# A change to a kernel

A Trainium2 kernel in raw Bass. Each change is traced through the code before it is run; then its result is given, and at the end why.

## The inputs

From the reference program:

~~~python
kernel_name = 'mk_rec_standalone_d1_rec_r8_4a066f'
_drawn_inputs = setup_inputs
def setup_inputs(seed: int=0):
    np.random.seed(seed)
    _w = jnp.asarray
    def _rec_inputs():
        import jax
        import jax.numpy as jnp
        _rk = jax.random.key(seed)
        r_x = -0.000292821 + 1.00034 * jax.random.normal(jax.random.fold_in(_rk, 1), (2048, 1024), jnp.float32)
        r_user_indices = jax.random.randint(jax.random.fold_in(_rk, 2), (2048,), 1, 9999, jnp.int32)
        r_item_indices = jax.random.randint(jax.random.fold_in(_rk, 3), (2048,), 2, 9994, jnp.int32)
        return (r_x, r_user_indices, r_item_indices)
    r_x, r_user_indices, r_item_indices = _rec_inputs()
    def _L0_rec_setup():
        import jax, jax.numpy as jnp
        import numpy as np
        IN_F = 1024
        OUT_F = 1024
        R = 16
        NUM_USERS = 1250
        NUM_ITEMS = 1250
        BATCH = 512
        SCALING = 32.0 / 16.0
        key = jax.random.key(seed)
        ks = jax.random.split(key, 9)
        return {'x': jax.random.normal(ks[0], (BATCH, IN_F), dtype=jnp.float32), 'user_indices': jax.random.randint(ks[1], (BATCH,), 0, NUM_USERS, dtype=jnp.int32), 'item_indices': jax.random.randint(ks[2], (BATCH,), 0, NUM_ITEMS, dtype=jnp.int32), 'W_base': jax.random.normal(ks[3], (OUT_F, IN_F), dtype=jnp.float32) * 0.02, 'b_base': jax.random.normal(ks[4], (OUT_F,), dtype=jnp.float32) * 0.02, 'A': jax.random.normal(ks[5], (R, IN_F), dtype=jnp.float32) * 0.02, 'B_user': jax.random.normal(ks[6], (NUM_USERS, OUT_F, R), dtype=jnp.float32) * 0.02, 'B_item': jax.random.normal(ks[7], (NUM_ITEMS, OUT_F, R), dtype=jnp.float32) * 0.02, 'W_common': jax.random.normal(ks[8], (OUT_F, R), dtype=jnp.float32) * 0.02}
    _L0_rec_all = _L0_rec_setup()
    _L0_rec_in = {k: v for k, v in _L0_rec_all.items() if k in ('W_base', 'b_base', 'A', 'B_user', 'B_item', 'W_common')}
    del _L0_rec_all
    return {'r_x': r_x, 'r_user_indices': r_user_indices, 'r_item_indices': r_item_indices, 'L0_rec_W_base': _L0_rec_in['W_base'], 'L0_rec_b_base': _L0_rec_in['b_base'], 'L0_rec_A': _L0_rec_in['A'], 'L0_rec_B_user': _L0_rec_in['B_user'], 'L0_rec_B_item': _L0_rec_in['B_item'], 'L0_rec_W_common': _L0_rec_in['W_common']}
def setup_inputs(seed=0):
    import zlib
    import numpy as np
    out = dict(_drawn_inputs(seed))
    spreads = {}
    factors = {}
    for name, (base, spread) in spreads.items():
        noise = np.random.default_rng([zlib.crc32(name.encode()), seed]).standard_normal(out[name].shape)
        drawn = base * np.exp(spread * noise) if base else spread * noise
        out[name] = jnp.asarray(drawn.astype(out[name].dtype))
    for name, factor in factors.items():
        out[name] = (out[name] * factor).astype(out[name].dtype)
    return out
~~~

## The kernel

This version passes the check below. Parts that the changes do not touch are left out, as marked.

~~~python
from contextlib import ExitStack
import concourse.bass as bass
from concourse import mybir
P = 128
BATCH, IN_F, OUT_F, R = 2048, 1024, 1024, 16
ROWS = 1250
TABLES = 2
KC = IN_F // P
BANK = 512
HALVES = OUT_F // BANK
TILES = BATCH // P
COLS = TILES * TABLES
UT = 2
UNITS = TILES // UT
US = UT * P
RING = 4
# ... lines 17 to 21 left out
SETS = 5
SINGLE = len(SINGLES)
BROUGHT = SINGLE
SETC = 7
ACC_OF = (0, 1, 2, 0, 1)
ACCS = 3
RB = 2
CHUNKS = R // RB
# ... lines 30 to 33 left out
WHO = 3
PARTS = 3
INFO = 2 * WHO + PARTS * R
MAINS = 3
BLOCKS = 8
# ... lines 39 to 47 stand in the diff
        return [(t, tab) for t in range(t0, t1)]
    ends = [max(t1 for of, t0, t1 in SINGLES if of == tab) for tab in range(TABLES)]
    return [(t, tab) for t in range(TILES) for tab in range(TABLES) if t >= ends[tab]]
BACK = cols_of(BROUGHT)
BACK_RUNS = ((0, 1), (1, len(BACK)))
FIRST_BACK = BACK[0][0]
BACK_TILES = TILES - FIRST_BACK
def brought_of(t):
# ... lines 56 to 61 stand in the diff
    return FIRST[h] if u == 0 else (h * n, (h + 1) * n)
def last_piece(u):
# ... lines 64 to 68 left out
def rec_kernel(nc, idx, x_t, w_t, a_t, bias, common_t, table, out):
    f32, f32r, i32, bf16 = mybir.dt.float32, mybir.dt.float32r, mybir.dt.int32, mybir.dt.bfloat16
    ALU, ACT, AX = mybir.AluOpType, mybir.ActivationFunctionType, mybir.AxisListType
    table_chunks = table.rearrange("n (c k) -> (n c) k", c=CHUNKS)
    ctx = ExitStack()
    with ctx:
        def sb(name, shape, dt=f32):
            return ctx.enter_context(nc.sbuf_tensor(name, shape, dt))
        def two(name, shape):
# ... lines 78 to 80 left out
            at, _ = nc.bump_sbuf(size)
# ... lines 82 to 85 left out
        def sem(name):
            return ctx.enter_context(nc.semaphore(name))
        x_raw, x_lo = two("x_lo", [P, RING, KC, US])
        w_raw, w_lo = two("w_lo", [P, KC, OUT_F])
        x_hi_raw, x_hi = two("x_hi", [P, RING, KC, US])
        acc = sb("acc", [P, ACCS, OUT_F])
        w_hi = sb("w_hi", [P, KC, OUT_F], f32r)
        sums = [acc[:, i, :] for i in ACC_OF]
        done_x = []
        for u, k0 in ((AFTER, 0), (AFTER + 1, KC // 2)):
            done_x.append(x_hi_raw[:, u % RING, :, :].rearrange("p k b -> p (k b)"))
            done_x.append(x_raw[:, u % RING, k0:KC, :].rearrange("p k b -> p (k b)"))
# ... lines 98 to 133 stand in the diff
        onehot = sb("onehot", [P, 2, SETC, P], bf16)
        fetch = sb("fetch", [P, SETS, CHUNKS], i32)
        to_row = sb("to_row", [P, SINGLE], i32)
# ... lines 137 to 143 stand in the diff
        longest = sb("longest", [P, 1])
        longest_i = sb("longest_i", [P, 1], i32)
# ... lines 146 to 150 left out
        over_fetch = sb("over_fetch", [P, TABLES, CHUNKS], i32)
        over_a = over_small[:, 128:128 + TABLES * R].rearrange("p (b r) -> p b r", r=R)
# ... lines 153 to 159 stand in the diff
        parts_ps = ps_b[:, 128 + 2 * WHO:128 + INFO].rearrange("p (h r) -> p h r", r=R)
        idx_loaded, a_loaded = sem("idx_loaded"), sem("a_loaded")
        x0_loaded = [sem(f"x0_loaded{i}") for i in range(len(FIRST))]
        x_loaded = [[sem(f"x_loaded{i}_{h}") for h in range(PIECES)] for i in range(RING)]
        w_loaded = [sem(f"w_loaded{k}") for k in range(KC)]
        w_half_loaded, x_first_hi, w_first_hi = sem("w_half_loaded"), sem("x_first_hi"), sem("w_first_hi")
        last_loaded, left_loaded = sem("last_loaded"), sem("left_loaded")
        gathered = [sem(f"gathered{i}") for i in range(SLOTS)]
        stored = [sem(f"stored{i}") for i in range(2)]
        added, set_written = sem("added"), sem("set_written")
        brought = [sem(f"brought{j}") for j in range(BACK_TILES)]
# ... lines 171 to 177 stand in the diff
        x_lo_done, w_lo_done, a_lo_done, shared_lo = sem("x_lo_done"), sem("w_lo_done"), sem("a_lo_done"), sem("shared_lo")
        common_spread, evacuated = sem("common_spread"), sem("evacuated")
        bank_a_filled, bank_a_taken = sem("bank_a_filled"), sem("bank_a_taken")
        bank_b_filled, bank_b_taken = sem("bank_b_filled"), sem("bank_b_taken")
        dve_step, in_set_ready, onehot_ready = sem("dve_step"), sem("in_set_ready"), sem("onehot_ready")
        a_split_ready, info_ready, low_ready = sem("a_split_ready"), sem("info_ready"), sem("low_ready")
        fetch_ready, back_ready = sem("fetch_ready"), sem("back_ready")
        rows_used, done_x_cleared, longest_ready = sem("rows_used"), sem("done_x_cleared"), sem("longest_ready")
        tile_done = sem("tile_done")
# ... lines 187 to 192 left out
        def turn_a(name):
            return TURNS_A.index(name)
        def turn_b(name):
            return TURNS_B.index(name)
# ... lines 197 to 201 left out
        def _(sp):
            def load_x(u, h):
                if u >= RING:
                    sp.wait_ge(tile_done, UT * (u - RING + 1))
                k0, k1 = piece_of(u, h)
                at, n = (u * KC + k0) * US, (k1 - k0) * US
                done = x0_loaded[h] if u == 0 else x_loaded[u % RING][h]
                sp.dma_start(x_piece(x_raw, u, h), x_t[:, at:at + n].rearrange("p (k b) -> p k b", b=US)).then_inc(done, 16)
            def load_w(k):
# ... lines 211 to 216 stand in the diff
            load_w(1)
            sp.dma_start(idx_i[:, :], idx).then_inc(idx_loaded, 16)
            sp.dma_start(a_raw[:, :, :], a_t).then_inc(a_loaded, 16)
# ... lines 220 to 232 left out
            for block_no, rows_of in enumerate((0, 0, 1, 1, 2, 2, 0, 1)):
                to = last_raw[block_no * R:(block_no + 1) * R, :]
# ... lines 235 to 239 left out
            for q in range(UT * HALVES):
                o = slice(q % HALVES * BANK, (q % HALVES + 1) * BANK)
                sp.dma_start(left_raw[q * LEFT:q * LEFT + R, :], common_t[:, o]).then_inc(left_loaded, 16)
                for bias_row in (BIAS_LO, BIAS_HI):
                    at = q * LEFT + bias_row
# ... lines 245 to 267 left out
        def _(pool):
# ... lines 269 to 272 left out
            pool.affine_select(out=below, in_=ones_f, compare_op=ALU.is_gt, fill=0.0, base=0,
                               pattern=[[1, P]], channel_multiplier=-1).then_inc(consts_ready, 1)
            pool.memset(table_at[:, :, 0:1], 0.0).then_inc(consts_ready, 1)
            pool.memset(table_at[:, :, 1:2], float(ROWS * CHUNKS)).then_inc(consts_ready, 1)
            pool.iota(position[:, :, :], pattern=[[0, SETS], [P, SETC]], base=0, channel_multiplier=1,
                      allow_small_or_imprecise_dtypes=True).then_inc(consts_ready, 1)
            pool.iota(who[:, :, :, 0, 0], pattern=[[0, TILES], [0, TABLES]], base=0, channel_multiplier=1,
                      allow_small_or_imprecise_dtypes=True).then_inc(who_ready, 1)
# ... lines 281 to 292 stand in the diff
            pool.memset(zero[:, :], 0.0).then_inc(cleared, 1)
            pool.wait_ge(cleared, 4)
# ... lines 295 to 375 left out
        def _(act):
            def make_x_hi(u, h):
                if u == 0:
                    act.wait_ge(x0_loaded[h], 16)
                else:
                    act.wait_ge(x_loaded[u % RING][h], 16 * (u // RING + (u % RING > 0)))
                act.activation(x_piece(x_hi, u, h), x_piece(x_raw, u, h), ACT.Copy).then_inc(x_hi_done, 1)
            def make_first_w_hi(o, loaded):
                act.wait_ge(loaded, 16)
                act.activation(w_hi[:, 0, o], w_raw[:, 0, o], ACT.Copy).then_inc(w_hi_done, 1)
            def make_w_hi(k):
# ... lines 387 to 393 stand in the diff
                act.wait_ge(a_rest_ready, u + 1)
                act.activation(a_parts[:, UT * u:UT * (u + 1), 1, :], a_rest[:, :, :], ACT.Copy).then_inc(a_part_done, 1)
            def spread_a(u):
# ... lines 397 to 399 left out
                if u >= 1:
                    act.wait_ge(bank_a_filled, turn_a(f"lt{u - 1}") + 1)
                split = a_split[:, u % 2, :, :].bitcast(f32)
# ... lines 403 to 408 stand in the diff
            def evacuate(n):
# ... lines 410 to 416 stand in the diff
                piece = done_x[n]
                act.activation(piece, zero[:, 0:1].broadcast_to([P, piece.shape[1]]), ACT.Copy).then_inc(done_x_cleared, 1)
# ... lines 419 to 423 left out
            make_x_hi(0, 1)
            make_w_hi(1)
# ... lines 426 to 432 stand in the diff
            make_x_hi(0, 4)
            make_x_hi(1, 0)
            make_x_hi(1, 1)
            make_w_hi(5)
            make_w_hi(6)
# ... lines 438 to 456 stand in the diff
            second_part(2)
# ... lines 458 to 463 stand in the diff
            second_part(3)
            spread_a(3)
            make_x_hi(4, 1)
# ... lines 467 to 472 stand in the diff
            second_part(4)
# ... lines 474 to 479 stand in the diff
            evacuate(5)
            copy_low(5)
# ... lines 482 to 487 stand in the diff
            evacuate(7)
            copy_low(6)
# ... lines 490 to 495 stand in the diff
            evacuate(9)
            clear_done_x(0)
# ... lines 498 to 504 left out
        def _(dve):
            steps = [0]
            def link(ins):
                steps[0] += 1
                ins.then_inc(dve_step, 1)
                dve.wait_ge(dve_step, steps[0])
            def make_x_lo(u, h):
                if high_pieces(u, h):
                    dve.wait_ge(x_hi_done, high_pieces(u, h))
                else:
                    dve.wait_ge(x_first_hi, 1)
                dve.tensor_tensor(x_piece(x_lo, u, h), x_piece(x_raw, u, h), x_piece(x_hi, u, h).bitcast(f32),
                                  ALU.subtract).then_inc(x_lo_done, 1)
            def make_first_w_lo(half):
                o = half_of(half)
                dve.wait_ge(w_hi_done, half + 1)
                dve.tensor_tensor(w_lo[:, 0, o], w_raw[:, 0, o], w_hi[:, 0, o].bitcast(f32),
                                  ALU.subtract).then_inc(w_lo_done, 1)
            def make_w_lo(k):
                dve.wait_ge(w_hi_done, k + 2)
                dve.tensor_tensor(w_lo[:, k, :], w_raw[:, k, :], w_hi[:, k, :].bitcast(f32),
                                  ALU.subtract).then_inc(w_lo_done, 1)
            def make_onehot(s):
# ... lines 528 to 534 stand in the diff
                dve.wait_ge(bank_b_filled, turn_b(f"rows{s}") + 1)
                n = SLOTS if s == 0 else 0
                done = dve.tensor_reduce(entry_who[:, s, :], who_ps, axis=AX.X, op=ALU.add)
                done.then_inc(bank_b_taken, 1)
                dve.wait_ge(bank_b_taken, turn_b(f"rows{s}") + 1)
# ... lines 540 to 544 left out
                dve.tensor_scalar(fetch[:, s, n:CHUNKS], chunk_no[:, n:CHUNKS], row_of, None,
                                  ALU.add).then_inc(fetch_ready, 1)
            def take_entries(s):
                dve.wait_ge(bank_b_filled, turn_b(f"ent{s}") + 1)
                dve.tensor_reduce(a_entry[:, s, :], parts_ps.rearrange("p h r -> p r h"),
# ... lines 550 to 568 stand in the diff
                    dve.wait_ge(common_spread, 2 * (u - 1))
                split = a_split[:, u % 2, :, :]
                dve.tensor_copy(split[:, :, 0:R], a_all[:, t0:t1, :]).then_inc(a_split_ready, 1)
                dve.wait_ge(a_split_ready, 2 * u + 1)
                dve.tensor_tensor(split[:, :, R:2 * R], a_all[:, t0:t1, :], split[:, :, 0:R].bitcast(f32),
                                  ALU.subtract).then_inc(a_split_ready, 1)
                dve.wait_ge(a_split_ready, 2 * (u + 1))
                split = split.bitcast(f32)
                def both(mask, n):
                    mask = mask[:, t0 * TABLES:t1 * TABLES].rearrange("p (t b) -> p t b", b=TABLES)
                    return mask.unsqueeze(3).broadcast_to([P, UT, TABLES, n])
                dve.wait_ge(a_part_done, 2 * u + 1)
                dve.tensor_tensor(a_rest[:, :, :], a_all[:, t0:t1, :], a_parts[:, t0:t1, 0, :],
                                  ALU.subtract).then_inc(a_rest_ready, 1)
                if u >= 1:
                    dve.wait_ge(bank_a_filled, turn_a(f"lt{u - 1}") + 1)
                dve.tensor_tensor(low[:, :, 0:4 * R].rearrange("p t (b r) -> p t b r", b=TABLES),
                                  split.unsqueeze(2).broadcast_to([P, UT, TABLES, 2 * R]),
                                  both(last_mask, 2 * R), ALU.mult).then_inc(low_ready, 1)
                dve.tensor_tensor(low[:, :, 6 * R:8 * R].rearrange("p t (b r) -> p t b r", b=TABLES),
                                  split[:, :, 0:R].unsqueeze(2).broadcast_to([P, UT, TABLES, R]),
                                  both(last_mask, R), ALU.mult).then_inc(low_ready, 1)
                dve.wait_ge(a_rest_ready, u + 1)
                dve.wait_ge(a_part_done, 2 * (u + 1))
# ... lines 593 to 599 stand in the diff
                    return dve.tensor_scalar(to, rows_r, a_r, None, ALU.mult)
                return dve.scalar_tensor_tensor(to, rows_r, a_r, to, ALU.mult, ALU.add)
            def row_products(s, chunks):
                to = sums[s]
                for c in chunks:
                    n = s * CHUNKS + c
                    if c == 0 and s >= ACCS:
                        dve.wait_ge(added, 16 * (s - ACCS + 1))
                    dve.wait_ge(gathered[n % SLOTS], 16 * (n // SLOTS + 1))
                    for j in range(RB):
                        r = c * RB + j
                        ins = multiply_rows(to, rows[:, n % SLOTS, j * OUT_F:(j + 1) * OUT_F], a_entry[:, s, r:r + 1], r == 0)
                        if j < RB - 1:
                            link(ins)
                    ins.then_inc(rows_used, 1)
                    dve.wait_ge(rows_used, n + 1)
            def sum_brought(t):
                of = brought_of(t)
# ... lines 618 to 623 stand in the diff
                dve.wait_ge(stored[t % 2], 16 * (t // 2))
                dve.tensor_tensor(out_sb[:, t % 2, o], from_psum, brought_sums[brought_of(t)[0]][:, o],
                                  ALU.add).then_inc(evacuated, 1)
            dve.wait_ge(x0_loaded[0], 16)
            dve.tensor_copy(x_piece(x_hi, 0, 0), x_piece(x_raw, 0, 0)).then_inc(x_first_hi, 1)
            dve.wait_ge(w_half_loaded, 16)
            dve.tensor_copy(w_hi[:, 0, QUARTER:BANK], w_raw[:, 0, QUARTER:BANK]).then_inc(w_first_hi, 1)
# ... lines 631 to 661 left out
            rank, in_all = rank_ps[:, :, 0:SETC], rank_ps[:, :, SETC]
# ... lines 663 to 666 left out
            dve.scalar_tensor_tensor(place[:, :, :], rank, 1.0, spare[:, :, :], ALU.add, ALU.add).then_inc(bank_b_taken, 1)
            dve.wait_ge(bank_b_taken, turn_b("rank") + 1)
            make_onehot(0)
            make_x_lo(0, 3)
# ... lines 671 to 748 stand in the diff
                sum_brought(t)
                if t < TILES - 1:
# ... lines 751 to 796 left out
        def _(pe):
            def wait_x_lo(u):
                pe.wait_ge(x_lo_done, low_pieces(u, last_piece(u)))
            def my_bank_a(name):
                if turn_a(name):
                    pe.wait_ge(bank_a_taken, turn_a(name))
            def my_bank_b(name):
                if turn_b(name):
                    pe.wait_ge(bank_b_taken, turn_b(name))
# ... lines 806 to 808 left out
            def rank_samples():
                pe.wait_ge(consts_ready, CONSTS)
                pe.wait_ge(in_set_ready, SINGLE + len(BACK_RUNS))
                for d in range(SETC, 0, -1):
                    pe.matmul(rank_ps[:, :, d:SETC + 1], ones, in_set[:, :, 0:SETC + 1 - d], start=(d == SETC),
                              stop=False, skip_group_check=True)
                pe.matmul(rank_ps[:, :, 0:SETC], below, in_set[:, :, :], start=False, stop=True,
# ... lines 816 to 826 stand in the diff
                pe.wait_ge(onehot_ready, s + 1)
                my_bank_b(f"rows{s}")
                for c, (t, tab) in enumerate(cols_of(s)):
                    done = pe.matmul(ps_b[:, 128:128 + 2 * WHO], onehot[:, s % 2, c, :],
                                     who[:, t, tab, :, :].rearrange("p w h -> p (w h)"), start=(c == 0),
                                     stop=(c == len(cols_of(s)) - 1))
                done.then_inc(bank_b_filled, 1)
            def pack_entries(s):
# ... lines 835 to 837 left out
                for c, (t, tab) in enumerate(cols_of(s)):
                    done = pe.matmul(ps_b[:, 128 + 2 * WHO:128 + INFO], onehot[:, s % 2, c, :],
# ... lines 840 to 842 left out
            def turn_low(u):
                pe.wait_ge(low_ready, 2 * (u + 1))
                pe.wait_ge(common_spread, 2 * (u + 1))
                my_bank_a(f"lt{u}")
                for j in range(UT):
                    pe.transpose(low_ps[:, j * P:(j + 1) * P], low[:, j, :], ident[:, :])
# ... lines 849 to 868 stand in the diff
                return done
            def first_tiles(k):
                h = [k0 <= k < k1 for k0, k1 in FIRST].index(True)
                o = [slice(half * BANK, (half + 1) * BANK) for half in range(HALVES)]
                x = [slice(j * P, (j + 1) * P) for j in range(UT)]
                if h:
                    pe.wait_ge(x_hi_done, high_pieces(0, h))
                else:
                    pe.wait_ge(x_first_hi, 1)
                for halves in ((0,), (1,)) if k == 0 else ((0, 1),):
                    pe.wait_ge(w_hi_done, halves[0] + 1 if k == 0 else k + 2)
                    if k == 0:
                        pe.wait_ge(w_first_hi, 1)
                    for half in halves:
                        for t in range(UT):
                            pe.matmul(main(t, half), x_hi[:, 0, k, x[t]], w_hi[:, k, o[half]], start=(k == 0), stop=False)
                    pe.wait_ge(x_lo_done, low_pieces(0, h))
                    for t in range(UT):
                        for half in halves:
                            pe.matmul(main(t, half), x_lo[:, 0, k, x[t]], w_hi[:, k, o[half]], start=False, stop=False)
                    pe.wait_ge(w_lo_done, halves[0] + 1 if k == 0 else k + 2)
                    for t in range(UT):
                        for half in halves:
                            pe.matmul(main(t, half), x_hi[:, 0, k, x[t]], w_lo[:, k, o[half]], start=False, stop=False)
            def left_of(u, starts, stop=False, tiles=range(UT)):
# ... lines 894 to 911 stand in the diff
            for k in range(3):
                first_tiles(k)
            rank_samples()
            first_tiles(3)
            first_tiles(4)
# ... lines 917 to 945 stand in the diff
            base(3, range(2, KC)).then_inc(tile_done, 1)
            for u in range(2, UNITS):
                t0, t1 = UT * u, UT * u + 1
# ... lines 949 to 952 left out
                base(t0, range(0, 1))
                if u == 2:
# ... lines 955 to 966 stand in the diff
                    pack_entries(2)
                    base(t0, range(2, 5))
                    pack_rows(3)
# ... lines 970 to 976 stand in the diff
                    base(t0, range(3, 4))
                    turn_low(6)
                    base(t0, range(4, KC)).then_inc(tile_done, 1)
                    base(t1, range(0, 1))
# ... lines 981 to 987 stand in the diff
                    pack_entries(4)
                    base(t0, range(2, KC)).then_inc(tile_done, 1)
                    base(t1, range(0, KC)).then_inc(tile_done, 1)
                elif u == 6:
                    base(t0, range(1, KC)).then_inc(tile_done, 1)
                    base(t1, range(0, KC)).then_inc(tile_done, 1)
# ... lines 994 to 1022 left out
~~~

## The check

Each version is built for the chip and then run in the instruction-level simulator with its race detector on. The run must end, and the outputs must be finite and agree with the reference within bounds. A version can fail by a data race, a semaphore race, a deadlock, NaN or inf, wrong values, a read of memory that it has not written, or a refusal by the build. The simulator fills memory that was never written with NaN and refuses most reads of bytes that still belong to an earlier tile.

## Change 1, to the kernel above

~~~diff
--- before.py
+++ after.py
@@ -39,9 +39,13 @@
 LEFT = 32
 BIAS_LO, BIAS_HI = R, R + 1
 NLT = UT * P + P
-TURNS_A = tuple(f"lt{u}" for u in range(UNITS))
-TURNS_B = ("rank", "rows0", "at0", "at1", "at2", "rows1", "ent0", "at3", "ent1", "rows2", "at4", "at5", "ent2",
-           "rows3", "at6", "ent3", "rows4", "at7", "ent4")
+SIDE = (P - 2 * R) // 2
+MAIN_F = OUT_F - SIDE
+BESIDE = R + SIDE
+TURNS_A = ("at0", "at1", "lt0", "at2", "lt1", "at3", "lt2", "lt3", "at4", "lt4", "at5", "lt5", "at6", "lt6", "at7",
+           "lt7")
+TURNS_B = ("rank", "rows0", "tu0", "tu1", "tu2", "rows1", "ent0", "tu3", "ent1", "rows2", "tu4", "tu5", "ent2",
+           "rows3", "tu6", "ent3", "rows4", "tu7", "ent4")
 def cols_of(s):
     if s < SINGLE:
         tab, t0, t1 = SINGLES[s]
@@ -56,6 +60,8 @@
     return [j for j, (of, tab) in enumerate(BACK) if of == t]
 def half_of(part):
     return slice(part * BANK, (part + 1) * BANK)
+def sides_before(n):
+    return min(n, FIRST_BACK) - UT
 QUARTER = BANK // 2
 def piece_of(u, h):
     n = KC // PIECES
@@ -98,36 +104,31 @@
         brought_sums = [piece[:, at:at + OUT_F] for piece in done_x for at in range(0, piece.shape[1], OUT_F)]
         set_sums = nc.dram_tensor("set_sums", (P, OUT_F), f32).ap()
         rows = sb("rows", [P, SLOTS, CHUNK])
-        a_hl = sb("a_hl", [P, KC, 2 * R], f32r)
+        a_w = sb("a_w", [P, KC, 2, BESIDE], f32r)
         out_sb = sb("out_sb", [P, 2, OUT_F])
         last_raw = out_sb[:, 0, :]
         left_raw = out_sb[:, 1, 0:BANK]
         last_w = sb("last_w", [P, OUT_F], f32r)
         left_w = sb("left_w", [P, BANK], f32r)
-        a_turned = sb("a_turned", [P, UT, 2 * R])
-        a_all = sb("a_all", [P, TILES, R])
+        at_sb = sb("at_sb", [P, US])
+        a_side = sb("a_side", [P, TILES, BESIDE])
+        a_all = a_side[:, :, 0:R]
         a_split = sb("a_split", [P, 2, UT, 2 * R], f32r)
         low = sb("low", [P, UT, BLOCKS * R])
         left = sb("left", [P, UT, 2, LEFT])
         low_t = sb("low_t", [P, LOW_RING, NLT], f32r)
-        idx_i = sb("idx_i", [P, COLS], i32)
         row = sb("row", [P, COLS])
-        wrap = sb("wrap", [P, COLS])
         row_at = sb("row_at", [P, COLS])
         table_at = sb("table_at", [P, TILES, TABLES])
-        in_mask = sb("in_mask", [P, COLS])
         last_mask = sb("last_mask", [P, COLS])
         in_set = sb("in_set", [P, SETS, SETC], bf16)
-        out_set = sb("out_set", [P, SETS, SETC])
-        position = sb("position", [P, SETS, SETC])
         place = sb("place", [P, SETS, SETC])
         total = sb("total", [P, SETS])
         who = sb("who", [P, TILES, TABLES, WHO, 2], bf16)
         a_parts = sb("a_parts", [P, TILES, PARTS, R], bf16)
         a_rest = sb("a_rest", [P, UT, R])
-        row_or_absent = sb("row_or_absent", [P, COLS])
         entry_who = sb("entry_who", [P, SETS, WHO])
-        count = sb("count", [P, US], bf16)
+        count = sb("count", [P, P], bf16)
         ident = sb("ident", [P, P])
         chunk_no = sb("chunk_no", [P, CHUNKS])
         minus, zero = sb("minus", [P, 1]), sb("zero", [P, 1])
@@ -137,7 +138,10 @@
         back = sb("back", [P, len(BACK)], i32)
         a_entry = sb("a_entry", [P, SETS, R])
         ones_f = rows[:, 0, 0:P]
-        spare = rows[:, 3, 0:SETS * SETC].rearrange("p (s j) -> p s j", j=SETC)
+        spare, position, out_set = [rows[:, 3, i * P:i * P + SETS * SETC].rearrange("p (s j) -> p s j", j=SETC)
+                                    for i in range(3)]
+        idx_i, wrap, in_mask, row_or_absent = [rows[:, 3, i * P:i * P + COLS] for i in range(3, 7)]
+        idx_i = idx_i.bitcast(i32)
         ones = rows[:, 2, 0:P // 2].bitcast(bf16)
         below = rows[:, 2, P // 2:P].bitcast(bf16)
         a_raw = rows[:, 1, 0:KC * R].rearrange("p (k r) -> p k r", r=R)
@@ -153,7 +157,8 @@
         main_ps = [pb(f"main_ps{i}", [P, OUT_F]) for i in range(MAINS)]
         ps_a = pb("ps_a", [P, BANK])
         ps_b = pb("ps_b", [P, BANK])
-        at_ps = ps_b[0:2 * R, 0:US]
+        at_ps = ps_a[:, 0:US]
+        turned_ps = ps_b[:, 0:US]
         low_ps = ps_a[:, 0:NLT]
         rank_ps = ps_b[:, 64:64 + SETS * (SETC + 1)].rearrange("p (s j) -> p s j", j=SETC + 1)
         who_ps = ps_b[:, 128:128 + 2 * WHO].rearrange("p (w h) -> p w h", h=2)
@@ -171,7 +176,7 @@
         ones_made, consts_ready, cleared = sem("ones_made"), sem("consts_ready"), sem("cleared")
         CONSTS = 8
         who_ready, rows_known, WHO_STEPS = sem("who_ready"), sem("rows_known"), 6
-        at_turned, a_known = sem("at_turned"), sem("a_known")
+        side_cleared, side_ready, side_added = sem("side_cleared"), sem("side_ready"), sem("side_added")
         a_part_done, a_rest_ready = sem("a_part_done"), sem("a_rest_ready")
         bf_ones_made = sem("bf_ones_made")
         x_hi_done, w_hi_done, a_hi_done, shared_hi = sem("x_hi_done"), sem("w_hi_done"), sem("a_hi_done"), sem("shared_hi")
@@ -211,6 +216,8 @@
                 sp.dma_start(w_raw[:, k, :], w_t[:, k, :]).then_inc(w_loaded[k], 16)
             def store(t):
                 sp.wait_ge(evacuated, t + 1)
+                if UT <= t < FIRST_BACK:
+                    sp.wait_ge(side_added, sides_before(t + 1))
                 sp.dma_start(out[t * P:(t + 1) * P, :], out_sb[:, t % 2, :]).then_inc(stored[t % 2], 16)
             load_x(0, 0)
             load_x(0, 1)
@@ -281,12 +288,13 @@
             pool.iota(who[:, :, :, 0, 1], pattern=[[P, TILES], [0, TABLES]], base=0, channel_multiplier=0,
                       allow_small_or_imprecise_dtypes=True).then_inc(who_ready, 1)
             pool.memset(who[:, :, :, 2, 1], 0.0).then_inc(who_ready, 1)
-            pool.iota(count[:, :], pattern=[[1, US]], base=1, channel_multiplier=0,
+            pool.iota(count[:, :], pattern=[[1, P]], base=1, channel_multiplier=0,
                       allow_small_or_imprecise_dtypes=True).then_inc(consts_ready, 1)
             pool.iota(chunk_no[:, :], pattern=[[1, CHUNKS]], base=0, channel_multiplier=0,
                       allow_small_or_imprecise_dtypes=True).then_inc(consts_ready, 1)
             pool.affine_select(out=ident[:, :], in_=ones_f, compare_op=ALU.is_equal, fill=0.0, base=0,
                                pattern=[[1, P]], channel_multiplier=-1).then_inc(consts_ready, 1)
+            pool.memset(a_w[:, :, :, R:BESIDE].bitcast(f32), 0.0).then_inc(side_cleared, 1)
             pool.memset(left_raw, 0.0).then_inc(cleared, 1)
             pool.memset(left[:, :, :, :], 0.0).then_inc(cleared, 1)
             pool.memset(minus[:, :], 0.0).then_inc(cleared, 1)
@@ -387,7 +395,7 @@
                 act.wait_ge(w_loaded[k], 16)
                 act.activation(w_hi[:, k, :], w_raw[:, k, :], ACT.Copy).then_inc(w_hi_done, 1)
             def first_part(u):
-                act.wait_ge(a_known, u + 1)
+                act.wait_ge(bank_b_taken, turn_b(f"tu{u}") + 1)
                 act.activation(a_parts[:, UT * u:UT * (u + 1), 0, :], a_all[:, UT * u:UT * (u + 1), :],
                                ACT.Copy).then_inc(a_part_done, 1)
             def second_part(u):
@@ -403,6 +411,16 @@
                 act.activation(low[:, :, 4 * R:6 * R], split, ACT.Copy).then_inc(common_spread, 1)
                 act.activation(left[:, :, :, 0:R], split[:, :, 0:R].unsqueeze(2).broadcast_to([P, UT, 2, R]),
                                ACT.Copy).then_inc(common_spread, 1)
+            def copy_at(u):
+                act.wait_ge(bank_a_filled, turn_a(f"at{u}") + 1)
+                if u:
+                    act.wait_ge(bank_b_filled, turn_b(f"tu{u - 1}") + 1)
+                act.activation(at_sb[:, :], at_ps, ACT.Copy).then_inc(bank_a_taken, 1)
+            def put_side():
+                act.wait_ge(bank_a_filled, turn_a("at0") + 1)
+                act.wait_ge(w_lo_done, KC + 1)
+                act.activation(a_w[:, :, 0, R:BESIDE], w_hi[:, :, MAIN_F:OUT_F].bitcast(f32), ACT.Copy).then_inc(side_ready, 1)
+                act.activation(a_w[:, :, 1, R:BESIDE], w_lo[:, :, MAIN_F:OUT_F].bitcast(f32), ACT.Copy).then_inc(side_ready, 1)
             def copy_low(u):
                 act.wait_ge(bank_a_filled, turn_a(f"lt{u}") + 1)
                 act.activation(low_t[:, u % LOW_RING, :], low_ps, ACT.Copy).then_inc(bank_a_taken, 1)
@@ -410,7 +428,8 @@
                 act.wait_ge(tile_done, n + 1)
                 if n >= 2:
                     act.wait_ge(stored[n % 2], 16 * (n // 2))
-                act.activation(out_sb[:, n % 2, :], main_ps[n % MAINS][:, :], ACT.Copy).then_inc(evacuated, 1)
+                c = OUT_F if n < UT else MAIN_F
+                act.activation(out_sb[:, n % 2, 0:c], main_ps[n % MAINS][:, 0:c], ACT.Copy).then_inc(evacuated, 1)
             def clear_done_x(n):
                 act.wait_ge(cleared, 4)
                 act.wait_ge(tile_done, UT * (AFTER + n // 2 + 1))
@@ -426,7 +445,7 @@
             make_x_hi(0, 2)
             make_w_hi(2)
             act.wait_ge(a_loaded, 16)
-            act.activation(a_hl[:, :, 0:R], a_raw[:, :, :], ACT.Copy, scale=2.0).then_inc(a_hi_done, 1)
+            act.activation(a_w[:, :, 0, 0:R], a_raw[:, :, :], ACT.Copy, scale=2.0).then_inc(a_hi_done, 1)
             make_w_hi(3)
             make_x_hi(0, 3)
             make_w_hi(4)
@@ -438,19 +457,23 @@
             make_x_hi(2, 0)
             make_x_hi(2, 1)
             make_w_hi(7)
+            copy_at(0)
             act.wait_ge(last_loaded, 16 * BLOCKS)
             act.activation(last_w[:, :], last_raw, ACT.Copy).then_inc(shared_hi, 1)
             act.wait_ge(left_loaded, 16 * 3 * UT * HALVES)
             act.activation(left_w[:, :], left_raw, ACT.Copy).then_inc(shared_hi, 1)
+            put_side()
             first_part(0)
             second_part(0)
             spread_a(0)
+            copy_at(1)
+            make_x_hi(3, 0)
+            copy_low(0)
             first_part(1)
-            copy_low(0)
+            make_x_hi(3, 1)
             second_part(1)
             spread_a(1)
-            make_x_hi(3, 0)
-            make_x_hi(3, 1)
+            copy_at(2)
             act.wait_ge(shared_lo, 2)
             evacuate(0)
             first_part(2)
@@ -458,6 +481,7 @@
             evacuate(1)
             copy_low(1)
             spread_a(2)
+            copy_at(3)
             copy_low(2)
             make_x_hi(4, 0)
             first_part(3)
@@ -467,6 +491,7 @@
             evacuate(2)
             copy_low(3)
             evacuate(3)
+            copy_at(4)
             make_x_hi(5, 0)
             make_x_hi(5, 1)
             first_part(4)
@@ -474,6 +499,7 @@
             spread_a(4)
             evacuate(4)
             copy_low(4)
+            copy_at(5)
             first_part(5)
             second_part(5)
             spread_a(5)
@@ -482,6 +508,7 @@
             make_x_hi(6, 0)
             make_x_hi(6, 1)
             evacuate(6)
+            copy_at(6)
             first_part(6)
             second_part(6)
             spread_a(6)
@@ -490,6 +517,7 @@
             make_x_hi(7, 0)
             make_x_hi(7, 1)
             evacuate(8)
+            copy_at(7)
             first_part(7)
             second_part(7)
             spread_a(7)
@@ -528,7 +556,7 @@
                 if s >= 2:
                     dve.wait_ge(bank_b_filled, turn_b(f"ent{s - 2}") + 1)
                 n = len(cols_of(s))
-                dve.tensor_tensor(onehot[:, s % 2, 0:n, :], count[:, 0:P].unsqueeze(1).broadcast_to([P, n, P]),
+                dve.tensor_tensor(onehot[:, s % 2, 0:n, :], count[:, :].unsqueeze(1).broadcast_to([P, n, P]),
                                   place[:, s, 0:n].unsqueeze(2).broadcast_to([P, n, P]),
                                   ALU.is_equal).then_inc(onehot_ready, 1)
             def take_rows(s):
@@ -550,19 +578,16 @@
                                   axis=AX.X, op=ALU.add).then_inc(bank_b_taken, 1)
                 dve.wait_ge(bank_b_taken, turn_b(f"ent{s}") + 1)
                 link(dve.tensor_scalar(a_entry[:, s, :], a_entry[:, s, :], entry_who[:, s, 2:3], None, ALU.mult))
-            def turn_a_values(u):
-                t0, t1 = UT * u, UT * (u + 1)
-                dve.wait_ge(bank_b_filled, turn_b(f"at{u}") + 1)
-                at = at_ps.rearrange("r (t q s) -> r t q s", t=UT, s=2 * R)
-                last = P // (2 * R) - 1
-                for q in range(last + 1):
-                    to = a_turned[q * 2 * R:(q + 1) * 2 * R, :, :]
-                    dve.transpose(out=to, in_=at[:, :, q, :]).then_inc(at_turned if q < last else bank_b_taken, 1)
-                dve.wait_ge(at_turned, last * (u + 1))
-                dve.wait_ge(bank_b_taken, turn_b(f"at{u}") + 1)
-                dve.tensor_tensor(a_all[:, t0:t1, :], a_turned[:, :, 0:R], a_turned[:, :, R:2 * R],
-                                  ALU.add).then_inc(a_known, 1)
-                dve.wait_ge(a_known, u + 1)
+            def take_turned(u):
+                dve.wait_ge(bank_b_filled, turn_b(f"tu{u}") + 1)
+                dve.tensor_reduce(a_side[:, UT * u:UT * (u + 1), :],
+                                  turned_ps.rearrange("p (t h r) -> p t r h", t=UT, h=2),
+                                  axis=AX.X, op=ALU.add).then_inc(bank_b_taken, 1)
+                dve.wait_ge(bank_b_taken, turn_b(f"tu{u}") + 1)
+            def add_side(t):
+                dve.wait_ge(evacuated, t + 1)
+                dve.tensor_tensor(out_sb[:, t % 2, MAIN_F:OUT_F], main_ps[t % MAINS][:, MAIN_F:OUT_F],
+                                  a_side[:, t, R:BESIDE], ALU.add).then_inc(side_added, 1)
             def spread_values(u):
                 t0, t1 = UT * u, UT * (u + 1)
                 if u >= 2:
@@ -593,7 +618,7 @@
                 dve.tensor_tensor(a_parts[:, t0:t1, 2, :], a_rest[:, :, :], a_parts[:, t0:t1, 1, :],
                                   ALU.subtract).then_inc(info_ready, 1)
             def take_a(u):
-                turn_a_values(u)
+                take_turned(u)
                 spread_values(u)
             def multiply_rows(to, rows_r, a_r, start):
                 if start:
@@ -618,6 +643,8 @@
                 dve.wait_ge(brought[t - FIRST_BACK], 16 * len(of))
                 for j in of[1:]:
                     link(dve.tensor_tensor(brought_sums[of[0]], brought_sums[of[0]], brought_sums[j], ALU.add))
+                beside = brought_sums[of[0]][:, MAIN_F:OUT_F]
+                link(dve.tensor_tensor(beside, beside, a_side[:, t, R:BESIDE], ALU.add))
             def evacuate_with_sums(t, from_psum, o, turn):
                 dve.wait_ge(tile_done, turn + 1)
                 dve.wait_ge(evacuated, turn)
@@ -671,78 +698,90 @@
             make_w_lo(4)
             make_x_lo(0, 4)
             dve.wait_ge(a_hi_done, 1)
-            dve.scalar_tensor_tensor(a_hl[:, :, R:2 * R], a_raw[:, :, :], 2.0, a_hl[:, :, 0:R].bitcast(f32),
+            dve.scalar_tensor_tensor(a_w[:, :, 1, 0:R], a_raw[:, :, :], 2.0, a_w[:, :, 0, 0:R].bitcast(f32),
                                      ALU.mult, ALU.subtract).then_inc(a_lo_done, 1)
             make_w_lo(5)
             take_rows(0)
+            make_w_lo(6)
             make_x_lo(1, 0)
-            make_w_lo(6)
-            make_onehot(1)
+            make_w_lo(7)
             make_x_lo(1, 1)
-            turn_a_values(0)
-            make_x_lo(2, 0)
-            spread_values(0)
-            make_w_lo(7)
-            make_x_lo(2, 1)
-            turn_a_values(1)
             dve.wait_ge(shared_hi, 1)
             dve.tensor_tensor(last_w[6 * R:8 * R, :], last_raw[6 * R:8 * R, :], last_w[6 * R:8 * R, :].bitcast(f32),
                               ALU.subtract).then_inc(shared_lo, 1)
+            take_turned(0)
+            make_x_lo(2, 0)
+            spread_values(0)
             dve.wait_ge(shared_hi, 2)
             dve.wait_ge(cleared, 10)
             dve.scalar_tensor_tensor(left_w[:, :], left_w[:, :].bitcast(f32), minus[:, 0:1], left_raw,
                                      ALU.mult, ALU.add).then_inc(shared_lo, 1)
+            make_x_lo(2, 1)
+            make_onehot(1)
+            take_turned(1)
+            make_x_lo(3, 0)
             spread_values(1)
-            turn_a_values(2)
-            make_x_lo(3, 0)
+            make_x_lo(3, 1)
+            take_turned(2)
             spread_values(2)
             take_rows(1)
-            make_x_lo(3, 1)
             take_entries(0)
             row_products(0, range(0, 2))
+            make_onehot(2)
             take_a(3)
-            make_onehot(2)
             dve.tensor_scalar(back[:, :], place[:, BROUGHT, 0:len(BACK)], -1.0, None, ALU.add).then_inc(back_ready, 1)
             row_products(0, range(2, 4))
             take_entries(1)
             make_x_lo(4, 0)
             row_products(0, range(4, 5))
+            add_side(2)
             make_x_lo(4, 1)
             row_products(0, range(5, 7))
             take_rows(2)
+            add_side(3)
             row_products(0, range(7, CHUNKS))
-            row_products(1, range(0, 2))
+            row_products(1, range(0, 1))
             take_a(4)
+            row_products(1, range(1, 2))
             make_x_lo(5, 0)
             make_x_lo(5, 1)
-            row_products(1, range(2, 5))
+            row_products(1, range(2, 3))
+            add_side(4)
+            row_products(1, range(3, 4))
             make_onehot(3)
             take_a(5)
-            row_products(1, range(5, 7))
+            row_products(1, range(4, 7))
             take_entries(2)
+            add_side(5)
             row_products(1, range(7, CHUNKS))
             row_products(2, range(0, 1))
             make_x_lo(6, 0)
             row_products(2, range(1, 2))
             make_x_lo(6, 1)
             take_rows(3)
+            add_side(6)
             row_products(2, range(2, 4))
+            take_a(6)
             make_onehot(4)
-            row_products(2, range(4, 5))
-            take_a(6)
-            row_products(2, range(5, 7))
+            row_products(2, range(4, 7))
             take_entries(3)
             row_products(2, range(7, CHUNKS))
+            add_side(7)
             make_x_lo(7, 0)
             row_products(3, range(0, 1))
             make_x_lo(7, 1)
             take_rows(4)
-            row_products(3, range(1, 3))
+            add_side(8)
+            row_products(3, range(1, 2))
             take_a(7)
-            row_products(3, range(3, 6))
+            row_products(3, range(2, 6))
             take_entries(4)
+            add_side(9)
             row_products(3, range(6, CHUNKS))
-            row_products(4, range(0, CHUNKS))
+            add_side(10)
+            row_products(4, range(0, 5))
+            add_side(11)
+            row_products(4, range(5, CHUNKS))
             link(dve.tensor_reduce(longest[:, :], total[:, :], axis=AX.X, op=ALU.max))
             dve.tensor_copy(longest_i[:, :], longest[:, :]).then_inc(longest_ready, 1)
             for t in range(FIRST_BACK, TILES):
@@ -816,11 +855,24 @@
                           skip_group_check=True).then_inc(bank_b_filled, 1)
             def rank_a(u):
                 wait_x_lo(u)
-                my_bank_b(f"at{u}")
+                if u:
+                    pe.wait_ge(side_ready, 2)
+                my_bank_a(f"at{u}")
+                both = a_w.rearrange("p k h r -> p k (h r)")
                 for k in range(KC):
-                    pe.matmul(at_ps, a_hl[:, k, :], x_hi[:, u % RING, k, :], start=(k == 0), stop=False)
-                    done = pe.matmul(at_ps[0:R, :], a_hl[:, k, 0:R], x_lo[:, u % RING, k, :], start=False,
+                    if k:
+                        pe.matmul(at_ps[0:BESIDE, :], a_w[:, k, 0, :], x_lo[:, u % RING, k, :], start=False, stop=False)
+                    done = pe.matmul(at_ps, both[:, k, :], x_hi[:, u % RING, k, :], start=(k == 0),
                                      stop=(k == KC - 1))
+                    if k == 0:
+                        pe.matmul(at_ps[0:BESIDE, :], a_w[:, k, 0, :], x_lo[:, u % RING, k, :], start=False, stop=False)
+                done.then_inc(bank_a_filled, 1)
+            def turn_at(u):
+                pe.wait_ge(bank_a_taken, turn_a(f"at{u}") + 1)
+                my_bank_b(f"tu{u}")
+                for j in range(UT):
+                    t = slice(j * P, (j + 1) * P)
+                    done = pe.transpose(turned_ps[:, t], at_sb[:, t], ident[:, :])
                 done.then_inc(bank_b_filled, 1)
             def pack_rows(s):
                 pe.wait_ge(who_ready, WHO_STEPS)
@@ -849,20 +901,24 @@
                 done = pe.transpose(low_ps[:, UT * P:NLT], left[:, :, :, :].rearrange("p t c r -> p (t c r)"),
                                     ident[:, :])
                 done.then_inc(bank_a_filled, 1)
+            def wait_main(t):
+                if t >= MAINS:
+                    pe.wait_ge(evacuated, t - MAINS + 1)
+                    if UT <= t - MAINS < FIRST_BACK:
+                        pe.wait_ge(side_added, sides_before(t - MAINS + 1))
             def main(t, half):
                 return main_ps[t % MAINS][:, half * BANK:(half + 1) * BANK]
             def base_step(t, part, k, start=False, stop=False):
                 u, j = divmod(t, UT)
-                x, o = slice(j * P, (j + 1) * P), half_of(part)
-                to = main(t, part)
+                x, o = slice(j * P, (j + 1) * P), slice(part * BANK, BANK if part == 0 else MAIN_F)
+                to = main_ps[t % MAINS][:, o]
                 pe.matmul(to, x_hi[:, u % RING, k, x], w_hi[:, k, o], start=start, stop=False)
                 pe.matmul(to, x_hi[:, u % RING, k, x], w_lo[:, k, o], start=False, stop=False)
                 return pe.matmul(to, x_lo[:, u % RING, k, x], w_hi[:, k, o], start=False, stop=stop)
             def base(t, ks, start=False, parts=range(HALVES), stop=True):
                 if 0 in ks:
                     wait_x_lo(t // UT)
-                    if t >= MAINS:
-                        pe.wait_ge(evacuated, t - MAINS + 1)
+                    wait_main(t)
                 for k in ks:
                     for part in parts:
                         done = base_step(t, part, k, start and k == 0, stop and k == KC - 1)
@@ -894,18 +950,17 @@
                 pe.wait_ge(shared_lo, 2)
                 pe.wait_ge(bank_a_taken, turn_a(f"lt{u}") + 1)
                 for j in tiles:
-                    if UT * u + j >= MAINS:
-                        pe.wait_ge(evacuated, UT * u + j - MAINS + 1)
+                    wait_main(UT * u + j)
                 for j in tiles:
                     for half in range(HALVES):
                         q = slice((j * HALVES + half) * LEFT, (j * HALVES + half + 1) * LEFT)
                         pe.matmul(main(UT * u + j, half), low_t[q, u % LOW_RING, UT * P:NLT], left_w[q, :],
-                                  start=starts[j], stop=stop)
+                                  start=starts[j], stop=stop, skip_group_check=(UT * u + j == UT))
             def last_of(t, stop=False):
                 u, j = divmod(t, UT)
                 for part in range(HALVES):
                     done = pe.matmul(main(t, part), low_t[:, u % LOW_RING, j * P:(j + 1) * P],
-                                     last_w[:, half_of(part)], start=False, stop=stop)
+                                     last_w[:, half_of(part)], start=False, stop=stop, skip_group_check=(t == UT))
                 return done
             pe.wait_ge(bf_ones_made, 1)
             keep_busy(40)
@@ -917,29 +972,36 @@
             pack_rows(0)
             first_tiles(5)
             pe.wait_ge(a_lo_done, 1)
+            pe.wait_ge(side_cleared, 1)
             rank_a(0)
             first_tiles(6)
+            turn_at(0)
+            first_tiles(7)
             rank_a(1)
-            first_tiles(7)
+            base(2, range(0, 1), start=True)
+            turn_at(1)
             turn_low(0)
-            base(2, range(0, 1), start=True)
+            base(2, range(1, 2))
             rank_a(2)
             left_of(0, (False, False))
             last_of(0, stop=True).then_inc(tile_done, 1)
             last_of(1, stop=True).then_inc(tile_done, 1)
+            turn_at(2)
+            base(2, range(2, 3))
+            pack_rows(1)
             turn_low(1)
-            base(2, range(1, 2))
-            pack_rows(1)
-            base(2, range(2, 3))
+            base(2, range(3, 4))
             pack_entries(0)
-            base(2, range(3, 4))
-            turn_low(2)
             base(2, range(4, 5))
             rank_a(3)
-            base(2, range(5, KC), stop=False)
+            base(2, range(5, 6))
+            turn_low(2)
+            base(2, range(6, 7))
+            turn_at(3)
             left_of(1, (False, True))
-            last_of(2, stop=True).then_inc(tile_done, 1)
+            last_of(2)
             last_of(3)
+            base(2, range(7, KC)).then_inc(tile_done, 1)
             base(3, range(0, 2))
             pack_entries(1)
             turn_low(3)
@@ -955,12 +1017,16 @@
                     pack_rows(2)
                     base(t0, range(1, 3))
                     rank_a(4)
-                    base(t0, range(3, KC)).then_inc(tile_done, 1)
+                    base(t0, range(3, 5))
+                    turn_at(4)
+                    base(t0, range(5, KC)).then_inc(tile_done, 1)
                     base(t1, range(0, 2))
                     turn_low(4)
                     base(t1, range(2, 4))
                     rank_a(5)
-                    base(t1, range(4, KC)).then_inc(tile_done, 1)
+                    base(t1, range(4, 6))
+                    turn_at(5)
+                    base(t1, range(6, KC)).then_inc(tile_done, 1)
                 elif u == 3:
                     base(t0, range(1, 2))
                     turn_low(5)
@@ -970,7 +1036,9 @@
                     base(t0, range(5, KC)).then_inc(tile_done, 1)
                     base(t1, range(0, 4))
                     rank_a(6)
-                    base(t1, range(4, KC)).then_inc(tile_done, 1)
+                    base(t1, range(4, 6))
+                    turn_at(6)
+                    base(t1, range(6, KC)).then_inc(tile_done, 1)
                 elif u == 4:
                     base(t0, range(1, 3))
                     pack_entries(3)
@@ -981,7 +1049,9 @@
                     pack_rows(4)
                     base(t1, range(1, 4))
                     rank_a(7)
-                    base(t1, range(4, KC)).then_inc(tile_done, 1)
+                    base(t1, range(4, 6))
+                    turn_at(7)
+                    base(t1, range(6, KC)).then_inc(tile_done, 1)
                 elif u == 5:
                     base(t0, range(1, 2))
                     turn_low(7)
~~~

### Trace

1. Hunks in order.
- Constants: SIDE=(128-32)/2=48, MAIN_F=976, BESIDE=64. TURNS_A gains `at*`; TURNS_B replaces `at*` by `tu*`. `sides_before` is new.
- Buffers: `a_hl` becomes `a_w` [P,8,2,64] f32r; `at_sb` and `a_side` are new, with `a_all` a view. `position`, `out_set`, `idx_i`, `wrap`, `in_mask` and `row_or_absent` move into `rows[:,3]`. `count` shrinks to P.
- PSUM: `at_ps` moves to ps_a, and `turned_ps` is ps_b[:,0:256].
- Semaphores: `side_cleared`, `side_ready`, `side_added`.
- SP: `store` also waits for `side_added`. Pool: memset of the side columns.
- ACT: `copy_at`, `put_side`, shorter `evacuate`, new order. DVE: `take_turned`, `add_side`, side added in `sum_brought`, new order.
- PE: new `rank_a`, `turn_at`, `wait_main`, narrower `base_step`, group-check skips for tile 2, new order.

2. Does the arithmetic hold? `both[:, k, :]` is [a_hi 16, w_hi side 48, a_lo 16, w_lo side 48], so x_hi times it fills partitions 0..127. x_lo times the high part adds into 0..63. After the transpose each tile has columns (h=2, r=64), and `"p (t h r) -> p t r h"` reduced over h sums the three products. A keeps its scale of 2 and the W columns carry none. `a_side[:,t,0:16]` is a, and 16:64 is the base product of columns 976..1023.

3. Start flags in `rank_a`: k=0 issues the full-width start=True matmul first and x_lo after it. For k=1..7 x_lo comes first and the full one last, with stop at k=7. `done` is thus the last of the group.

4. Who writes `a_w` before its first read? Pool zeroes R:64 and PE waits `side_cleared`; a_hi and a_lo are covered by `a_lo_done`. Does `put_side` race `rank_a(0)`? It waits `bank_a_filled` for at0, incremented by the final matmul. Its `w_lo_done` wait for 9 is met by two halves plus k=1..7, all issued on DVE before `take_turned(0)`. `rank_a(1)` waits `side_ready` 2. Unit 0 gets zero sides, and tiles 0 and 1 do not use them. Whether the builder objects to an f32 memset under an f32r read is not something the Trainium skill says; this stays a small build risk.

5. Turn lists. PE fills bank A by at0, at1, lt0, at2, lt1, at3, lt2, lt3, at4, lt4, at5, lt5, at6, lt6, at7, lt7, equal to TURNS_A. ACT's printed takes match, as far as copy_at(7); copy_low(7) lies in unprinted lines. Bank B on PE: rank, rows0, tu0..2, rows1, ent0, tu3, ent1, rows2, tu4, tu5, ent2, rows3, tu6, ent3, rows4, tu7, ent4. DVE takes in that order. Each bank has one taker engine, so the waits mean one increment each and PE never meets a reader in the same bank.

6. `at_sb` reuse: `copy_at(u)` waits for `tu{u-1}` filled, and `turn_at` waits for the at turn taken. Both directions close.

7. Tile 2's PSUM columns 976..1023: `base(2, range(0, 1), start=True)` on columns 512:976 clears bits over the whole 2 KiB bank, per the Trainium skill's PSUM page. `left_of(1, (False, True))` therefore overwrites 976..1023, and `last_of(2)` adds. For columns 0..975 both accumulate. k=7 comes later and carries `tile_done` 3. For tile 3 left_of starts over the whole bank and base adds to the narrower part. Values are right; unstopped side columns are no hazard on the chip, since a synchronised read is allowed.

8. Evacuation: ACT reads 0:976 of both banks, DVE reads 976:1024 of the second. A same-bank read pair would collide, but `add_side` begins with `dve.wait_ge(evacuated, t + 1)`. PE reuse: tile 5 waits evacuated 3 and side_added 1; tile 9 waits 7 and 5; tile 14 waits 12 and 10; tile 15 follows tile 12, which has no add_side. The printed calls are t=2..11, ten in all, which implies FIRST_BACK=12. SINGLES is left out; 25 single columns and 7 brought ones would agree with it. `store(2)` waits side_added 1 and `store(11)` waits 10. The next `evacuate` into the same out_sb slot waits for that store.

9. Brought tiles: `sum_brought` adds the side to `brought_sums[of[0]]` with `link`, after the DMA wait, before `evacuate_with_sums` reads it. Each side was written by DVE earlier with a wait.

10. Deadlock, first trips. rank_a(0) → copy_at(0) → turn_at(0). ACT then needs shared loads, put_side and first_part(0) (tu0 taken). second_part(0) needs spread_values(0), which DVE reaches after shared_hi 1 and x_lo(2,0), both made earlier by ACT. copy_at(1) then releases turn_at(1). DVE spread_values(1) needs lt0 filled; turn_low(0) waits only on unit 0. spread_values(1) follows x_lo(3,0), whose x_hi(3,0) ACT makes before first_part(1). spread_values(2) needs lt1: PE runs turn_low(1) before pack_entries(0), and pack_rows(1) before it needs only tu2 taken. The chain runs.

11. Middle and late trips. Before tile 5, PE needs add_side(2). DVE precedes that with entries(1), gathers and x_lo(4,0), and ACT evacuates 2 after x_hi(4,1), whose load needs tile_done 2. Before tile 7 it needs add_side(4), after take_a(4), whose turn_at(4) is in u=2. At u=3 rows3 precedes tu6; DVE takes rows3, does add_side(6) (tile_done 7 already posted before tile 7's rank_a), then take_a(6). At u=4 add_side(8) waits for tile 8, finished before turn_at(7). Tile 14 needs add_side(11), after row_products(4, 0..4), which waits on gathers and `added` only. No cycle appears; the SP loop's order is left out.

12. Moved scratch in `rows[:,3]`: offsets 0,128,...,768 are each at most 35 floats wide, so disjoint. Does a gather overwrite them? Row numbers for gathering come from take_rows(0), after `place` was computed from rank and after pack_rows waited for `who_ready`; the scratch belongs to those earlier steps. The Pool wait lines are left out, but the data chain orders them.

13. Space: growth is a_w +3072, a_side +3072, at_sb less a_turned +768, count -256, moved tensors -792, net 5864 bytes. Printed tensors with 4 row slots and a LOW_RING of 2 add to about 212,600 bytes against about 208 KiB. `over_small`, SLOTS and LOW_RING are left out, so the total cannot be formed; a refusal here is the leading risk, and the trimming of `count` and small tensors looks fitted to the limit.

14. Operands: the reduce has one PSUM input and `add_side` has one PSUM and one SBUF input. Transposes are fp32 to fp32. Pool touches only SBUF. All legal.

15. Weighing: no ordering or value fault was found. The riskiest new access is DVE's read of main_ps columns 976:1024, closed by `dve.wait_ge(evacuated, t + 1)` and by `wait_main`. Remaining doubt is the build (space, f32r producer). The forecast is a pass.

Verdict before the run: it passes the check (chance of passing: 75 in 100).

### Result

The version passed the check. It also gave the right result on a Trainium2 chip.

## Why change 1 passed

A near version failed with a data race:

~~~text
RaceCondition: Single-core race (core 0)
READ(w_hi) without proper synchronization with prior op WRITE(w_hi) which is Activation instruction #17, but this READ is only synchronized with Activation instructions through #16.
Prior Instruction I-570 : ACT Activation wait:S[w_loaded6]>=16 out=[dt.float32r@w_hi_set+6144:[[8192, 128], [1, 1024]]] in=[dt.float32@w_lo_raw_51_set+6144:[[8192, 128], [1, 1024]], 0, 1, 0] func=ActivationFunctionType.Copy  update:S[w_hi_done]++1
[cut]
~~~

From that version to this one:

~~~diff
--- before.py
+++ after.py
@@ -419,6 +419,6 @@
             def put_side():
                 act.wait_ge(bank_a_filled, turn_a("at0") + 1)
+                act.wait_ge(w_lo_done, KC + 1)
                 act.activation(a_w[:, :, 0, R:BESIDE], w_hi[:, :, MAIN_F:OUT_F].bitcast(f32), ACT.Copy).then_inc(side_ready, 1)
-                act.wait_ge(w_lo_done, KC + 1)
                 act.activation(a_w[:, :, 1, R:BESIDE], w_lo[:, :, MAIN_F:OUT_F].bitcast(f32), ACT.Copy).then_inc(side_ready, 1)
             def copy_low(u):
@@ -961,5 +961,5 @@
                 for part in range(HALVES):
                     done = pe.matmul(main(t, part), low_t[:, u % LOW_RING, j * P:(j + 1) * P],
-                                     last_w[:, half_of(part)], start=False, stop=stop)
+                                     last_w[:, half_of(part)], start=False, stop=stop, skip_group_check=(t == UT))
                 return done
             pe.wait_ge(bf_ones_made, 1)
@@ -999,8 +999,8 @@
             base(2, range(6, 7))
             turn_at(3)
-            base(2, range(7, KC), stop=False)
             left_of(1, (False, True))
-            last_of(2, stop=True).then_inc(tile_done, 1)
+            last_of(2)
             last_of(3)
+            base(2, range(7, KC)).then_inc(tile_done, 1)
             base(3, range(0, 2))
             pack_entries(1)
~~~

The easiest place to break is `put_side`, where ACT reads `w_hi[:, :, MAIN_F:OUT_F]` for all eight k slices soon after its own `make_w_hi` calls. `bank_a_filled` for at0 does not cover them all. Before `rank_a(0)`, PE ran `first_tiles(5)`, which waits `w_hi_done` for 5 + 2 = 7, so at0 vouches for slices 0 to 5 only.

`act.wait_ge(w_lo_done, KC + 1)` covers the rest. The ninth increment comes from `make_w_lo(7)`, itself behind `dve.wait_ge(w_hi_done, k + 2)`, which is 9, the last `w_hi` write. The same wait covers every `w_lo` slice for the second copy.

The near version had that wait between the two copies. Its message names I-570, the ACT write waiting on `w_loaded6`, as instruction #17, with the read synchronized only through #16. That fits at0's coverage ending at slice 5. The reader is not named; it is likely the first `put_side` copy. With that reader, the message implies the deciding rule: an ACT read after an ACT write needs a semaphore path or an explicit drain, and queue order does not count. The Trainium skill's VectorE page says likewise that AWS's compiler treats a same-engine read-after-write as needing a semaphore.

The other two differences reorder tile 2's closing matmuls and skip its group check; the message does not touch them. Whether the near version would misread on a chip: not run.

The trace in hindsight. The forecast was right. Step 4 cites the deciding wait, but only to show that the wait for 9 is met. It asks about `a_w` against `rank_a(0)`, and never asks what orders the reads of `w_hi` slices 6 and 7, so the real risk was closed by luck.

Step 10, "turn_low(0) waits only on unit 0": it also waits for `bank_a_taken` 2, at1's take. Step 10, "both made earlier by ACT": x_lo(2,0) is made by DVE, and ACT makes only the x_hi(2,0) that it reads. Step 10, "needs only tu2 taken": `pack_rows(1)` also waits `onehot_ready` 2 and `who_ready`. Step 11, "gathers and `added` only": `row_products` also waits `rows_used` and `dve_step`. No cycle follows from these.

The pass settles the space doubt of step 13 and the f32 memset doubt of step 4. Steps 5, 8, 11 and 12 rested partly on left-out lines.

To carry over. When a new copy reads a buffer that the same engine filled slice by slice, check that the wait ahead of it covers the last slice, not just those the named consumer had needed. Follow the semaphore chain with numbers instead of trusting the queue's order.
